# Audio attention: hi/lo evacuation of the turned probabilities from PSUM, with clean-up of the unit-bank helper and an unused semaphore

A Trainium2 kernel in raw Bass, reviewed for correctness before it was run.

## The reference

~~~python
import numpy as np
import jax
import jax.numpy as jnp
def _softmax(x, axis=-1):
    return jax.nn.softmax(x, axis=axis)
def _gelu(x):
    return jax.nn.gelu(x, approximate=True)
def _silu(x):
    return jax.nn.silu(x)
def _sigmoid(x):
    return jax.nn.sigmoid(x)
def _layernorm(x, axis=-1, eps=1e-05):
    m = jnp.mean(x, axis=axis, keepdims=True)
    v = jnp.var(x, axis=axis, keepdims=True)
    return (x - m) / jnp.sqrt(v + eps)
def _scatter_add(tgt, idx, src, axis=0):
    return tgt.at[idx].add(src)
def _segment_sum(src, seg, n):
    return jax.ops.segment_sum(src, seg, n)
kernel_name = 'mk_xattn_seq_d2_seqx_r8_e5b3ff'
def setup_inputs(seed: int=0):
    np.random.seed(seed)
    _w = jnp.asarray
    def _rec_inputs():
        import jax
        import jax.numpy as jnp
        _rk = jax.random.key(seed)
        x = -0.0005207 + 1.001 * jax.random.normal(jax.random.fold_in(_rk, 1), (8, 56, 256), jnp.float32)
        _lenS = 56 - jax.random.randint(jax.random.fold_in(_rk, 7), (8,), 0, max(1, 56 // 4) + 1, jnp.int32)
        _lenS2 = 1500 - jax.random.randint(jax.random.fold_in(_rk, 8), (8,), 0, max(1, 1500 // 4) + 1, jnp.int32)
        _ctx_2048P = jax.random.normal(jax.random.fold_in(_rk, 11), (8, 16, 256), jnp.float32)
        _ctx_2048c = jax.random.dirichlet(jax.random.fold_in(_rk, 511), 0.3 * jnp.ones((16,), jnp.float32), (8, 1500))
        _ctx_2048t = jnp.einsum('bsk,bkd->bsd', _ctx_2048c, _ctx_2048P)
        _ctx_2048t = _ctx_2048t * jax.lax.rsqrt(jnp.mean(jnp.square(_ctx_2048t)) + 1e-12) * 0.953939
        ctx_2048 = 2.81802e-05 + 1.00001 * (_ctx_2048t + 0.3 * jax.random.normal(jax.random.fold_in(_rk, 611), (8, 1500, 256), jnp.float32))
        _validS = jnp.arange(56)[None, :] < _lenS[:, None]
        _validS2 = jnp.arange(1500)[None, :] < _lenS2[:, None]
        _causal = jnp.tril(jnp.ones((56, 56), dtype=bool))
        mask_BxS2_bf1 = jnp.ones((8, 1500), dtype=bool)
        return (x, ctx_2048, mask_BxS2_bf1)
    x, ctx_2048, mask_BxS2_bf1 = _rec_inputs()
    def _L0_xattn_setup():
        import jax, jax.numpy as jnp
        import numpy as np
        B, Q, S1, S2 = (4, 32, 256, 256)
        D, H, K, F = (256, 16, 128, 1024)
        LN_EPS = 1e-05
        def _layer_norm(x, scale, offset):
            mu = jnp.mean(x, axis=-1, keepdims=True)
            var = jnp.var(x, axis=-1, keepdims=True)
            return (x - mu) * jax.lax.rsqrt(var + LN_EPS) * scale + offset
        def _cross_attention(q_in, kv_in, wq, bq, wk, bk, wv, bv, wo, bo, bias_k, bias_v):
            b, q_len, _ = q_in.shape
            t = kv_in.shape[1]
            qh = (q_in @ wq + bq).reshape(b, q_len, H, K)
            kh = (kv_in @ wk + bk).reshape(b, t, H, K)
            vh = (kv_in @ wv + bv).reshape(b, t, H, K)
            kh = jnp.concatenate([kh, jnp.broadcast_to(bias_k, (b, 1, H, K))], axis=1)
            vh = jnp.concatenate([vh, jnp.broadcast_to(bias_v, (b, 1, H, K))], axis=1)
            scale = jnp.sqrt(jnp.asarray(K, q_in.dtype))
            logits = jnp.einsum('bqhk,bthk->bhqt', qh, kh) / scale
            weights = jax.nn.softmax(logits, axis=-1)
            ctx = jnp.einsum('bhqt,bthk->bqhk', weights, vh).reshape(b, q_len, H * K)
            return ctx @ wo + bo
        def _forward(x, xf_1, xf_2, ln1_scale, ln1_offset, wq1, bq1, wk1, bk1, wv1, bv1, wo1, bo1, bias_k1, bias_v1, ln2_scale, ln2_offset, wq2, bq2, wk2, bk2, wv2, bv2, wo2, bo2, bias_k2, bias_v2, ln_mlp_scale, ln_mlp_offset, w_fc1, b_fc1, w_fc2, b_fc2):
            res = x
            h = _layer_norm(x, ln1_scale, ln1_offset)
            x = res + _cross_attention(h, xf_1, wq1, bq1, wk1, bk1, wv1, bv1, wo1, bo1, bias_k1, bias_v1)
            res = x
            h = _layer_norm(x, ln2_scale, ln2_offset)
            x = res + _cross_attention(h, xf_2, wq2, bq2, wk2, bk2, wv2, bv2, wo2, bo2, bias_k2, bias_v2)
            h = _layer_norm(x, ln_mlp_scale, ln_mlp_offset)
            h = jax.nn.gelu(h @ w_fc1 + b_fc1, approximate=False) @ w_fc2 + b_fc2
            return x + h
        key = jax.random.key(seed)
        ks = iter(jax.random.split(key, 64))
        def rn(shape, s=0.02):
            return jax.random.normal(next(ks), shape, jnp.float32) * s
        inp = {'x': rn((B, Q, D), 1.0), 'xf_1': rn((B, S1, D), 1.0), 'xf_2': rn((B, S2, D), 1.0)}
        for i in (1, 2):
            inp[f'ln{i}_scale'] = jnp.ones((D,), jnp.float32)
            inp[f'ln{i}_offset'] = jnp.zeros((D,), jnp.float32)
            inp[f'wq{i}'] = rn((D, H * K))
            inp[f'bq{i}'] = jnp.zeros((H * K,), jnp.float32)
            inp[f'wk{i}'] = rn((D, H * K))
            inp[f'bk{i}'] = jnp.zeros((H * K,), jnp.float32)
            inp[f'wv{i}'] = rn((D, H * K))
            inp[f'bv{i}'] = jnp.zeros((H * K,), jnp.float32)
            inp[f'wo{i}'] = rn((H * K, D))
            inp[f'bo{i}'] = jnp.zeros((D,), jnp.float32)
            inp[f'bias_k{i}'] = rn((1, 1, H, K))
            inp[f'bias_v{i}'] = rn((1, 1, H, K))
        inp['ln_mlp_scale'] = jnp.ones((D,), jnp.float32)
        inp['ln_mlp_offset'] = jnp.zeros((D,), jnp.float32)
        inp['w_fc1'] = rn((D, F))
        inp['b_fc1'] = jnp.zeros((F,), jnp.float32)
        inp['w_fc2'] = rn((F, D))
        inp['b_fc2'] = jnp.zeros((D,), jnp.float32)
        return inp
    _L0_xattn_all = _L0_xattn_setup()
    _L0_xattn_in = {k: v for k, v in _L0_xattn_all.items() if k in ('ln1_scale', 'ln1_offset', 'wq1', 'bq1', 'wk1', 'bk1', 'wv1', 'bv1', 'wo1', 'bo1', 'bias_k1', 'bias_v1', 'ln2_scale', 'ln2_offset', 'wq2', 'bq2', 'wk2', 'bk2', 'wv2', 'bv2', 'wo2', 'bo2', 'bias_k2', 'bias_v2', 'ln_mlp_scale', 'ln_mlp_offset', 'w_fc1', 'b_fc1', 'w_fc2', 'b_fc2')}
    del _L0_xattn_all
    def _L1_xattn_setup():
        import jax, jax.numpy as jnp
        import numpy as np
        HIDDEN = 256
        HEADS = 16
        HEAD_DIM = HIDDEN // HEADS
        LN_EPS = 1e-05
        GATE_INIT = 0.5
        def _layer_norm(x, gamma, beta):
            mu = jnp.mean(x, axis=-1, keepdims=True)
            var = jnp.mean(jnp.square(x - mu), axis=-1, keepdims=True)
            return (x - mu) * jax.lax.rsqrt(var + LN_EPS) * gamma + beta
        key = jax.random.key(seed)
        ks = jax.random.split(key, 8)
        B, T_TEXT, T_AUDIO = (4, 256, 1500)
        s = 0.02
        return {'hidden_states': jax.random.normal(ks[0], (B, T_TEXT, HIDDEN), jnp.float32), 'audio_kv': jax.random.normal(ks[1], (B, T_AUDIO, HIDDEN), jnp.float32), 'audio_attention_mask': jnp.ones((B, T_AUDIO), dtype=bool), 'Wq': jax.random.normal(ks[2], (HIDDEN, HIDDEN), jnp.float32) * s, 'Wk': jax.random.normal(ks[3], (HIDDEN, HIDDEN), jnp.float32) * s, 'Wv': jax.random.normal(ks[4], (HIDDEN, HIDDEN), jnp.float32) * s, 'Wo': jax.random.normal(ks[5], (HIDDEN, HIDDEN), jnp.float32) * s, 'ln_gamma': jnp.ones((HIDDEN,), jnp.float32), 'ln_beta': jnp.zeros((HIDDEN,), jnp.float32), 'gate': jnp.array([GATE_INIT], jnp.float32)}
    _L1_xattn_all = _L1_xattn_setup()
    _L1_xattn_in = {k: v for k, v in _L1_xattn_all.items() if k in ('Wq', 'Wk', 'Wv', 'Wo', 'ln_gamma', 'ln_beta', 'gate')}
    del _L1_xattn_all
    return {'x': x, 'ctx_2048': ctx_2048, 'mask_BxS2_bf1': mask_BxS2_bf1, 'L0_xattn_ln1_scale': _L0_xattn_in['ln1_scale'], 'L0_xattn_ln1_offset': _L0_xattn_in['ln1_offset'], 'L0_xattn_wq1': _L0_xattn_in['wq1'], 'L0_xattn_bq1': _L0_xattn_in['bq1'], 'L0_xattn_wk1': _L0_xattn_in['wk1'], 'L0_xattn_bk1': _L0_xattn_in['bk1'], 'L0_xattn_wv1': _L0_xattn_in['wv1'], 'L0_xattn_bv1': _L0_xattn_in['bv1'], 'L0_xattn_wo1': _L0_xattn_in['wo1'], 'L0_xattn_bo1': _L0_xattn_in['bo1'], 'L0_xattn_bias_k1': _L0_xattn_in['bias_k1'], 'L0_xattn_bias_v1': _L0_xattn_in['bias_v1'], 'L0_xattn_ln2_scale': _L0_xattn_in['ln2_scale'], 'L0_xattn_ln2_offset': _L0_xattn_in['ln2_offset'], 'L0_xattn_wq2': _L0_xattn_in['wq2'], 'L0_xattn_bq2': _L0_xattn_in['bq2'], 'L0_xattn_wk2': _L0_xattn_in['wk2'], 'L0_xattn_bk2': _L0_xattn_in['bk2'], 'L0_xattn_wv2': _L0_xattn_in['wv2'], 'L0_xattn_bv2': _L0_xattn_in['bv2'], 'L0_xattn_wo2': _L0_xattn_in['wo2'], 'L0_xattn_bo2': _L0_xattn_in['bo2'], 'L0_xattn_bias_k2': _L0_xattn_in['bias_k2'], 'L0_xattn_bias_v2': _L0_xattn_in['bias_v2'], 'L0_xattn_ln_mlp_scale': _L0_xattn_in['ln_mlp_scale'], 'L0_xattn_ln_mlp_offset': _L0_xattn_in['ln_mlp_offset'], 'L0_xattn_w_fc1': _L0_xattn_in['w_fc1'], 'L0_xattn_b_fc1': _L0_xattn_in['b_fc1'], 'L0_xattn_w_fc2': _L0_xattn_in['w_fc2'], 'L0_xattn_b_fc2': _L0_xattn_in['b_fc2'], 'L1_xattn_Wq': _L1_xattn_in['Wq'], 'L1_xattn_Wk': _L1_xattn_in['Wk'], 'L1_xattn_Wv': _L1_xattn_in['Wv'], 'L1_xattn_Wo': _L1_xattn_in['Wo'], 'L1_xattn_ln_gamma': _L1_xattn_in['ln_gamma'], 'L1_xattn_ln_beta': _L1_xattn_in['ln_beta'], 'L1_xattn_gate': _L1_xattn_in['gate']}
def reference(x, ctx_2048, mask_BxS2_bf1, L0_xattn_ln1_scale, L0_xattn_ln1_offset, L0_xattn_wq1, L0_xattn_bq1, L0_xattn_wk1, L0_xattn_bk1, L0_xattn_wv1, L0_xattn_bv1, L0_xattn_wo1, L0_xattn_bo1, L0_xattn_bias_k1, L0_xattn_bias_v1, L0_xattn_ln2_scale, L0_xattn_ln2_offset, L0_xattn_wq2, L0_xattn_bq2, L0_xattn_wk2, L0_xattn_bk2, L0_xattn_wv2, L0_xattn_bv2, L0_xattn_wo2, L0_xattn_bo2, L0_xattn_bias_k2, L0_xattn_bias_v2, L0_xattn_ln_mlp_scale, L0_xattn_ln_mlp_offset, L0_xattn_w_fc1, L0_xattn_b_fc1, L0_xattn_w_fc2, L0_xattn_b_fc2, L1_xattn_Wq, L1_xattn_Wk, L1_xattn_Wv, L1_xattn_Wo, L1_xattn_ln_gamma, L1_xattn_ln_beta, L1_xattn_gate):
    import jax
    import jax.numpy as jnp
    def _L0_xattn_ref(x, xf_1, xf_2, ln1_scale, ln1_offset, wq1, bq1, wk1, bk1, wv1, bv1, wo1, bo1, bias_k1, bias_v1, ln2_scale, ln2_offset, wq2, bq2, wk2, bk2, wv2, bv2, wo2, bo2, bias_k2, bias_v2, ln_mlp_scale, ln_mlp_offset, w_fc1, b_fc1, w_fc2, b_fc2):
        import jax, jax.numpy as jnp
        import numpy as np
        B, Q, S1, S2 = (4, 32, 256, 256)
        D, H, K, F = (256, 16, 128, 1024)
        LN_EPS = 1e-05
        def _layer_norm(x, scale, offset):
            mu = jnp.mean(x, axis=-1, keepdims=True)
            var = jnp.var(x, axis=-1, keepdims=True)
            return (x - mu) * jax.lax.rsqrt(var + LN_EPS) * scale + offset
        def _cross_attention(q_in, kv_in, wq, bq, wk, bk, wv, bv, wo, bo, bias_k, bias_v):
            b, q_len, _ = q_in.shape
            t = kv_in.shape[1]
            qh = (q_in @ wq + bq).reshape(b, q_len, H, K)
            kh = (kv_in @ wk + bk).reshape(b, t, H, K)
            vh = (kv_in @ wv + bv).reshape(b, t, H, K)
            kh = jnp.concatenate([kh, jnp.broadcast_to(bias_k, (b, 1, H, K))], axis=1)
            vh = jnp.concatenate([vh, jnp.broadcast_to(bias_v, (b, 1, H, K))], axis=1)
            scale = jnp.sqrt(jnp.asarray(K, q_in.dtype))
            logits = jnp.einsum('bqhk,bthk->bhqt', qh, kh) / scale
            weights = jax.nn.softmax(logits, axis=-1)
            ctx = jnp.einsum('bhqt,bthk->bqhk', weights, vh).reshape(b, q_len, H * K)
            return ctx @ wo + bo
        def _forward(x, xf_1, xf_2, ln1_scale, ln1_offset, wq1, bq1, wk1, bk1, wv1, bv1, wo1, bo1, bias_k1, bias_v1, ln2_scale, ln2_offset, wq2, bq2, wk2, bk2, wv2, bv2, wo2, bo2, bias_k2, bias_v2, ln_mlp_scale, ln_mlp_offset, w_fc1, b_fc1, w_fc2, b_fc2):
            res = x
            h = _layer_norm(x, ln1_scale, ln1_offset)
            x = res + _cross_attention(h, xf_1, wq1, bq1, wk1, bk1, wv1, bv1, wo1, bo1, bias_k1, bias_v1)
            res = x
            h = _layer_norm(x, ln2_scale, ln2_offset)
            x = res + _cross_attention(h, xf_2, wq2, bq2, wk2, bk2, wv2, bv2, wo2, bo2, bias_k2, bias_v2)
            h = _layer_norm(x, ln_mlp_scale, ln_mlp_offset)
            h = jax.nn.gelu(h @ w_fc1 + b_fc1, approximate=False) @ w_fc2 + b_fc2
            return x + h
        return _forward(x, xf_1, xf_2, ln1_scale, ln1_offset, wq1, bq1, wk1, bk1, wv1, bv1, wo1, bo1, bias_k1, bias_v1, ln2_scale, ln2_offset, wq2, bq2, wk2, bk2, wv2, bv2, wo2, bo2, bias_k2, bias_v2, ln_mlp_scale, ln_mlp_offset, w_fc1, b_fc1, w_fc2, b_fc2)
    def _L1_xattn_ref(hidden_states, audio_kv, audio_attention_mask, Wq, Wk, Wv, Wo, ln_gamma, ln_beta, gate):
        import jax, jax.numpy as jnp
        import numpy as np
        HIDDEN = 256
        HEADS = 16
        HEAD_DIM = HIDDEN // HEADS
        LN_EPS = 1e-05
        GATE_INIT = 0.5
        def _layer_norm(x, gamma, beta):
            mu = jnp.mean(x, axis=-1, keepdims=True)
            var = jnp.mean(jnp.square(x - mu), axis=-1, keepdims=True)
            return (x - mu) * jax.lax.rsqrt(var + LN_EPS) * gamma + beta
        B, Tt, D = hidden_states.shape
        Ta = audio_kv.shape[1]
        scale = HEAD_DIM ** (-0.5)
        a = _layer_norm(audio_kv, ln_gamma, ln_beta)
        Q = (hidden_states @ Wq.T).reshape(B, Tt, HEADS, HEAD_DIM).transpose(0, 2, 1, 3)
        K = (a @ Wk.T).reshape(B, Ta, HEADS, HEAD_DIM).transpose(0, 2, 1, 3)
        V = (a @ Wv.T).reshape(B, Ta, HEADS, HEAD_DIM).transpose(0, 2, 1, 3)
        scores = jnp.einsum('bhtd,bhsd->bhts', Q, K) * scale
        mask = audio_attention_mask[:, None, None, :]
        scores = jnp.where(mask, scores, jnp.float32(-jnp.inf))
        attn = jax.nn.softmax(scores, axis=-1)
        out = jnp.einsum('bhts,bhsd->bhtd', attn, V)
        out = out.transpose(0, 2, 1, 3).reshape(B, Tt, D)
        out = out @ Wo.T
        return hidden_states + jnp.tanh(gate) * out
    x = _L0_xattn_ref(x, ctx_2048, ctx_2048, L0_xattn_ln1_scale, L0_xattn_ln1_offset, L0_xattn_wq1, L0_xattn_bq1, L0_xattn_wk1, L0_xattn_bk1, L0_xattn_wv1, L0_xattn_bv1, L0_xattn_wo1, L0_xattn_bo1, L0_xattn_bias_k1, L0_xattn_bias_v1, L0_xattn_ln2_scale, L0_xattn_ln2_offset, L0_xattn_wq2, L0_xattn_bq2, L0_xattn_wk2, L0_xattn_bk2, L0_xattn_wv2, L0_xattn_bv2, L0_xattn_wo2, L0_xattn_bo2, L0_xattn_bias_k2, L0_xattn_bias_v2, L0_xattn_ln_mlp_scale, L0_xattn_ln_mlp_offset, L0_xattn_w_fc1, L0_xattn_b_fc1, L0_xattn_w_fc2, L0_xattn_b_fc2)
    x = _L1_xattn_ref(x, ctx_2048, mask_BxS2_bf1, L1_xattn_Wq, L1_xattn_Wk, L1_xattn_Wv, L1_xattn_Wo, L1_xattn_ln_gamma, L1_xattn_ln_beta, L1_xattn_gate)
    return x
_drawn_inputs = setup_inputs
def setup_inputs(seed=0):
    import zlib
    import numpy as np
    out = dict(_drawn_inputs(seed))
    spreads = {'L0_xattn_ln1_scale': (1.0, 0.6),
     'L0_xattn_ln1_offset': (0.0, 0.8),
     'L0_xattn_bq1': (0.0, 0.8),
     'L0_xattn_bk1': (0.0, 2.0),
     'L0_xattn_bv1': (0.0, 0.1),
     'L0_xattn_bo1': (0.0, 0.1),
     'L0_xattn_ln2_scale': (1.0, 0.6),
     'L0_xattn_ln2_offset': (0.0, 0.8),
     'L0_xattn_bq2': (0.0, 0.8),
     'L0_xattn_bk2': (0.0, 2.0),
     'L0_xattn_bv2': (0.0, 0.1),
     'L0_xattn_bo2': (0.0, 0.1),
     'L0_xattn_ln_mlp_scale': (1.0, 0.6),
     'L0_xattn_ln_mlp_offset': (0.0, 0.694),
     'L0_xattn_b_fc1': (0.0, 0.1),
     'L0_xattn_b_fc2': (0.0, 0.1),
     'L1_xattn_ln_gamma': (1.0, 0.6),
     'L1_xattn_ln_beta': (0.0, 0.8)}
    factors = {'L0_xattn_wq1': 8.0,
     'L0_xattn_wk1': 8.0,
     'L0_xattn_bias_k1': 64.0,
     'L0_xattn_bias_v1': 64.0,
     'L0_xattn_wq2': 8.0,
     'L0_xattn_wk2': 8.0,
     'L0_xattn_bias_k2': 64.0,
     'L0_xattn_bias_v2': 64.0,
     'L1_xattn_Wq': 8.0,
     'L1_xattn_Wk': 8.0}
    for name, (base, spread) in spreads.items():
        noise = np.random.default_rng([zlib.crc32(name.encode()), seed]).standard_normal(out[name].shape)
        drawn = base * np.exp(spread * noise) if base else spread * noise
        out[name] = jnp.asarray(drawn.astype(out[name].dtype))
    for name, factor in factors.items():
        out[name] = (out[name] * factor).astype(out[name].dtype)
    return out
~~~

## The kernel before

This version passed the check below.

Parts that the change does not touch are left out, as marked.

~~~python
from contextlib import ExitStack
import concourse.bass as bass
from concourse import mybir
ALU = mybir.AluOpType
ACT = mybir.ActivationFunctionType
F32 = mybir.dt.float32
F16 = mybir.dt.float16
BF16 = mybir.dt.bfloat16
U8 = mybir.dt.uint8
AX_X = mybir.AxisListType.X
B, Q, D, T, H, F = 8, 56, 256, 1500, 16, 1024
P = 128
DC = D // P
NQ = B * Q
R = H * Q
RT = R // P
NT = -(-T // P)
TC = NT * P
LAST = T - (NT - 1) * P
TILES = B * RT
QP = NQ // 4
NB = 3
CW = T // NB
TPB = NT // NB
HPC = 4
WCH = H // HPC
L = 3
KD = 128
KA = D // H
HA = P // KA
HA_ACT = 5
AR = HA * Q
APAD = 4 * P
W_SCALE = 64.0
TOK_SCALE = 16.0
GROUP_A = 4
PIECES = 4
JP = NT // PIECES
EPS = 1e-5
QK_SCALE = KD ** -0.5 / W_SCALE ** 2
PROB_SCALE = 4096.0
UP = 2.0 ** 14
LAG = 2
MASKED = 1e30
FC = F // P
PACK = {}
# ... lines 47 to 55 left out
NPACK = _at
def build(nc, x_t, ctx_nat, ctx_t, mask, pack, vrows, a_scale, a_offset, gate, wq, wk, wv, wo, w1, w2, scratch, out):
    es = ExitStack()
    with es:
        def sb(name, shape, dt=F32):
            return es.enter_context(nc.sbuf_tensor(name, shape, dt))
        def sem(name):
            return es.enter_context(nc.semaphore(name))
# ... lines 64 to 71 left out
        arena = sb("arena", [P, probT_bytes // 4])
        probT = arena[:, :].bitcast(F16).rearrange("p (s j r) -> p s j r", s=2, j=NT)
        prob = sb("prob", [P, 2, T + 4])
        WSL = DC * HPC * P
# ... lines 76 to 118 left out
        rsum = sb("rsum", [P, 2, 2])
        stats = sb("stats", [P, B, NT, 6])
        mu = sb("mu", [P, B * NT])
        rstd = sb("rstd", [P, B * NT])
        stt = sb("stt", [P, 2, B * NT])
        mrb = sb("mrb", [P, 2, NT])
        a_sc = sb("a_sc", [P, D])
        a_of = sb("a_of", [P, D])
        mask8 = sb("mask8", [P, T], U8)
        anym = sb("anym", [P, 4])
        tg = sb("tg", [P, 2])
        flat = qc[:, :, :].rearrange("p b n -> p (b n)")
        n0 = B * 2 * DC * APAD // 2
        qbd = flat[:, 0:n0].bitcast(F16).rearrange("p (b s c r) -> p b s c r", b=B, s=2, c=DC)
        keyT = flat[:, n0:n0 + 2 * DC * T].bitcast(F16).rearrange("p (i s c t) -> p i s c t", i=2, s=2, c=DC)
        aT = ctxT[:, 0, :, :, :]
        spare = ctxT[:, 1, :, :, :].rearrange("p s c t -> p (s c t)")
        wkv = spare[:, 0:4 * DC * D].rearrange("p (w s c e) -> p w s c e", w=2, s=2, c=DC)
        wqo = spare[:, 4 * DC * D:8 * DC * D].bitcast(F32).rearrange("p (w c e) -> p w c e", w=2, c=DC)
        attnT = small[:, 0:DC * NQ].rearrange("p (c n) -> p c n", c=DC)
        picked = small[:, DC * NQ:DC * NQ + AR]
        qhl = small[:, 2 * NQ:4 * NQ].bitcast(F16).rearrange("p (m s n) -> p m s n", m=2, s=2)
        hm = sb("hm", [P, HA])
        hms = sb("hms", [P, HA])
        S = [es.enter_context(nc.psum_tensor(f"S{i}", [P, 512], F32)) for i in range(NB)]
        TB = [es.enter_context(nc.psum_tensor(f"TB{i}", [P, 512], F32)) for i in range(2)]
        PV = [es.enter_context(nc.psum_tensor(f"PV{i}", [P, 512], F32)) for i in range(2)]
        M = es.enter_context(nc.psum_tensor("M", [P, 512], F32))
        QB = [S[0], S[1], PV[0], PV[1]]
        rs = S[0][:, 8:8 + NQ]
        in_x = sem("in_x")
        in_aud = sem("in_aud")
        in_pack = sem("in_pack")
        passed = sem("passed")
        w_full = [sem(f"w_full{k}") for k in range(4)]
        stage_full = [sem(f"stage_full{k}") for k in range(4)]
        stage_free = sem("stage_free")
        mask_full = sem("mask_full")
        mask_ready = sem("mask_ready")
        const_ready = sem("const_ready")
        bkd_ready = sem("bkd_ready")
        bvd_ready = sem("bvd_ready")
        bvm_ready = sem("bvm_ready")
        mean_ready = sem("mean_ready")
        xc_ready = sem("xc_ready")
        sq_ready = sem("sq_ready")
        var_ready = sem("var_ready")
        std_ready = sem("std_ready")
        rs_ready = sem("rs_ready")
        xn_ready = sem("xn_ready")
        h_ready = sem("h_ready")
        x_ready = sem("x_ready")
        q_mm = sem("q_mm")
        qp_mm = sem("qp_mm")
        qp_hi = sem("qp_hi")
        qp_lo = sem("qp_lo")
        tok_scores = sem("tok_scores")
        tok_ready = sem("tok_ready")
        tokrow_full = [sem(f"tokrow_full{k}") for k in range(2)]
        split_hi = sem("split_hi")
        norm_step = sem("norm_step")
        a_ready = sem("a_ready")
        m_mm = sem("m_mm")
        m_hi = sem("m_hi")
        m_lo = sem("m_lo")
        w_hi = sem("w_hi")
        w_lo = sem("w_lo")
# ... lines 186 to 200 left out
        turned = sem("turned")
        pt_hi = sem("pt_hi")
        pt_lo = sem("pt_lo")
        pv_done = sem("pv_done")
        avg_ready = sem("avg_ready")
# ... lines 206 to 248 left out
        def slot_uses(l, b, natural):
            return 2 * B * l + 2 * b + (2 if natural else 1) if l < 2 else 4 * B + b + 1
        chunks = []
        W_Q, W_O = [], []
        for l in range(2):
            W_Q.append(len(chunks))
            for n in range(2 * WCH):
                chunks.append(((wq, wk)[n % 2][l][n // 2], (qp_mm, DC * (H * l + HPC * (n // 2 + 1)))))
            W_O.append(len(chunks))
            for n in range(2 * WCH):
                chunks.append(((wv, wo)[n % 2][l][n // 2], (wo_mm, H * l + HPC * (n // 2 + 1))))
        W_KV = len(chunks)
        chunks += [(wk[2], None), (wv[2], None)]
        W_M = len(chunks)
        chunks += [((w1, w2)[n % 2][n // 2], ((f1_mm, f2_mm)[n % 2], 4 * (n // 2 + 1))) for n in range(4)]
        def split_of(i):
            n = i // 2
            w = chunks[n][0].shape[1] // 2
            part = slice(i % 2 * w, (i % 2 + 1) * w)
            if W_KV <= n < W_M:
                to = [wkv[:, n - W_KV, s, :, :].rearrange("p c e -> p (c e)")[:, part] for s in range(2)]
            else:
                to = [w16[:, n % 4, s, part] for s in range(2)]
            return [wring[:, n % 4, part]] + to
        UB = [M, PV[1]]
        NFILL = PIECES * DC
        NKU = DC * NB
        NVU = NT // 2
        MU = NFILL + NKU + NVU
        UNITS = [[0, 1], [2, 3, 4], [8, 9, 5], [6, 10, 7], [11, 12, 14], [13, 15, 16], [17, 18, 19]]
        SEQ = [u for units in UNITS for u in units]
        UNITS_AT = [[SEQ.index(u) for u in units] for units in UNITS]
        EARLY_STEPS = 3
        EARLY = sum(len(units) for units in UNITS[:EARLY_STEPS])
        HEAD_UNITS = {6: 0, 7: 1, 8: 2, 9: 3, 11: 4, 12: 5, 13: 6, 14: 7}
        LN_UNITS = [[8, 9], [10, 11], [12], list(range(13, MU))]
        MLP_UNITS = list(range(EARLY))
        def unit_of(b, at):
            early = isinstance(b, int) and (b == 0 or (b == 1 and at < EARLY))
            banks = [M, S[1]] if early else UB
            return (at if isinstance(b, int) and b == 0 else SEQ[at]), banks[at % 2]
        def units_at(l, s, first, last):
            return [] if l < 2 or last or (first and s < EARLY_STEPS) else UNITS_AT[s]
        def unit_out(b, par, at, half):
            u, bank = unit_of(b, at)
            if u < NFILL + NKU:
                n, m = divmod(u - NFILL, DC)
                return keyT[:, par, half, m, n * CW:(n + 1) * CW], bank[:, 0:CW]
            c = 2 * (u - NFILL - NKU)
            return nat[:, par, half, c:c + 2, :].rearrange("p j d -> p (j d)"), bank[:, :]
        def turn_bank(tpar, f, spare):
            return (TB + PV)[f] if spare else TB[(3 * tpar + f) % 2]
        def has_spare(s, first):
            return int(first and 1 <= s < GROUP_A)
        def col(name, c):
            a = PACK[name] + c
            return pk[:, a:a + 1]
        def apart(eng):
            eng.sem_inc(passed, 1)
        SETS = ((S[0], S[1], S[2]), (TB[0], TB[1], M))
        def width(c):
            return LAST if c == NT - 1 else P
        def slots(body):
            for b in range(B):
                body(b, b % 2, b == 0, b == B - 1)
        def pv_part(s):
            if s == 0:
                return (0, 2, 3, 1)
            if s <= 3:
                return (1, s - 1, 3, 1)
            return (0, s - 5, 3, 0) if s > 4 else None
        def group(grp):
            return slice(grp * AR, (grp + 1) * AR), NT * 3
        block = es.enter_context(nc.Block())
        @block.sync
        def _(sp):
            def weights(lo, hi):
                for n in range(lo, hi):
                    if n >= 4:
                        sp.wait_ge(w_lo, 2 * (n - 3))
                    src = chunks[n][0]
                    sp.dma_start(wring[:, n % 4, 0:src.shape[1]], src).then_inc(w_full[n % 4], 16)
            def piece(l, b, k, natural):
                if l < 2:
                    n = 8 * (B * l + b) + (4 if natural else 0) + k
                    if n >= 4:
                        sp.wait_ge(stage_free, n - 3)
                    if B * l + b > B and not natural:
                        sp.wait_ge(stats_done, 4 * (b - 1) + k + 1)
                elif b == 0:
                    sp.wait_ge(stage_free, 16 * B + k - 3)
                    sp.wait_ge(stats_done, 4 * (B - 1) + k + 1)
                else:
                    sp.wait_ge(m_mm, MU * (b - 1) + SEQ.index(DC * k + DC - 1) + 1)
                if natural:
                    src = ctx_nat[b, :, k * JP * D:(k + 1) * JP * D]
                    dst = stage[:, k, :]
                else:
                    w = T * DC // PIECES
                    src = ctx_t[b, :, k * w:(k + 1) * w]
                    dst = stageT[:, k, :]
                sp.dma_start(dst, src).then_inc(stage_full[k], 16)
            def token_row(l, b):
                g = B * l + b
# ... lines 353 to 436 left out
        def _(pool):
# ... lines 438 to 449 left out
            for l in range(2):
                for i in range(2):
                    src = bkd16[:, l, i, :].unsqueeze(2).broadcast_to([P, H, H])
                    ins = nc.gpsimd.affine_select(out=bkm[:, l, i, :, :], in_=src, compare_op=ALU.is_equal, fill=0.0,
                                                  base=0, pattern=[[1, H], [-1, H]], channel_multiplier=0)
                ins.then_inc(const_ready, 1)
            def split(g, natural):
# ... lines 457 to 463 left out
                for k in range(PIECES):
                    pool.wait_ge(stage_full[k], 16 * slot_uses(l, b, natural))
                    if natural:
                        src = stageN[:, k, :, :]
                        hi, lo = (nat[:, par, i, k * JP:(k + 1) * JP, :] for i in range(2))
                    else:
                        w = T * DC // PIECES
                        src = stageT[:, k, :]
                        hi, lo = (ctxT[:, par, i, k * w // T, (k * w) % T:(k * w) % T + w] for i in range(2))
                    nc.gpsimd.tensor_copy(hi, src).then_inc(split_hi, 1)
                    pool.wait_ge(split_hi, 8 * g + (4 if natural else 0) + k + 1)
                    nc.gpsimd.tensor_tensor(lo, src, hi, ALU.subtract).then_inc(stage_free, 1)
            link(nc.gpsimd.memset(hm[:, :], 1.0))
            link(nc.gpsimd.affine_select(out=hm[:, :], in_=hm[:, :], compare_op=ALU.is_ge, fill=0.0, base=0,
# ... lines 478 to 481 left out
            def normalise(b):
# ... lines 483 to 485 left out
                base = 9 * b
                for i, src in enumerate((mu, rstd)):
                    ins = nc.gpsimd.tensor_copy(mrb[:, i, :], src[:, b * NT:(b + 1) * NT])
                ins.then_inc(norm_step, 1)
                pool.wait_ge(norm_step, base + 1)
                for k in range(PIECES):
                    pool.wait_ge(stage_full[k], 16 * slot_uses(2, b, True))
                    for j in range(JP):
                        c = k * JP + j
                        ins = nc.gpsimd.tensor_scalar(stageN[:, k, j, :], stageN[:, k, j, :], mrb[:, 0, c:c + 1],
                                                      mrb[:, 1, c:c + 1], ALU.subtract, ALU.mult)
                    ins.then_inc(norm_step, 1)
                    pool.wait_ge(norm_step, base + 2 + 2 * k)
# ... lines 499 to 520 left out
        def _(pe):
# ... lines 522 to 544 left out
            PASSES = ((0, 0), (0, 1), (1, 0))
# ... lines 546 to 634 left out
            def audio_scores(b, s, par, first):
# ... lines 636 to 638 left out
                if s == 0:
                    pe.wait_ge(m_lo, MU * b + SEQ.index(NFILL + NKU - 1) + 1)
                for c in range(NB):
                    if first and s == 0 and c == 1:
                        pe.wait_ge(m_lo, MU + EARLY)
                    if not (first and s == 0):
                        pe.wait_ge(max_part, 3 * t + c - 2)
# ... lines 646 to 654 left out
            def turn(t, tpar, f, spare):
# ... lines 656 to 658 left out
                if n >= 1:
                    pe.wait_ge(pt_lo, n)
                bank = turn_bank(tpar, f, spare)
                for j in range(TPB):
# ... lines 663 to 666 left out
                ins.then_inc(turned, 1)
            def average(b, par, grp, lo, hi):
                rows, _ = group(grp)
                if lo == 0 and grp == 0:
                    pe.wait_ge(m_lo, MU * b + MU)
                for m in range(lo, hi):
                    j, i = divmod(m, 3)
                    w = width(j)
                    if i == 0 and j % TPB == 0:
                        pe.wait_ge(pt_lo, 3 * (RT * b + (GROUP_A if grp == 0 else RT)) - 2 + j // TPB)
                    pi, ci = ((0, 0), (1, 0), (0, 1))[i]
                    if m == 0 and not (b == 0 and grp == 0):
# ... lines 679 to 838 left out
        def _(act):
# ... lines 840 to 859 left out
            def weights_high(i):
                n = i // 2
                act.wait_ge(w_full[n % 4], 16 * (n // 4 + 1))
                if n >= 4 and not W_KV <= n < W_M and chunks[n - 4][1]:
                    act.wait_ge(*chunks[n - 4][1])
                raw, hi, _ = split_of(i)
                nc.scalar.activation(hi, raw, ACT.Copy, scale=W_SCALE).then_inc(w_hi, 1)
            def query_projection(l):
                for h in range(H + 1):
# ... lines 869 to 876 left out
                    if h > 0:
                        for c in range(DC):
# ... lines 879 to 881 left out
                            nc.scalar.activation(o, QB[n % 4][:, 0:NQ].rearrange("p (b q) -> p b q", b=B),
                                                 ACT.Copy, scale=QK_SCALE).then_inc(qp_hi, 1)
                table(ACT.Exp)
                act.wait_ge(tok_scores, l + 1)
                nc.scalar.activation(tok_hl[:, 0, :], M[0:H, 0:NQ], ACT.Copy, scale=QK_SCALE).then_inc(tok_hi, 1)
            def exponentiate(l, t, c):
                i = t % 2
                w = CW + 1 if c == NB - 1 else CW
                if c == 0:
                    act.wait_ge(negmax_ready, t + 1)
# ... lines 892 to 895 left out
            def probs_high(t):
                i = t % 2
                act.wait_ge(exp_done, 3 * t + 3)
                if t >= 2:
                    act.wait_ge(pt_full[i], 16 * (t // 2))
                nc.scalar.activation(ph[:, i, 0:T], prob[:, i, 0:T], ACT.Copy, scale=UP).then_inc(ph_hi, 1)
            def average_high(t):
                i = t % 2
                act.wait_ge(pv_done, t + 1)
                act.wait_ge(scale_ready, t + 1)
                if t >= 2:
                    act.wait_ge(av_full[i], 16 * (t // 2))
                nc.scalar.activation(av[:, i, 0:D], PV[i][:, 0:D], ACT.Copy, scale=rsc[:, t % 4, 1:2]).then_inc(av_hi, 1)
            def attention(l):
                for x in range(TILES + LAG + 1):
                    t = TILES * l + x
                    if x > LAG:
                        average_high(t - LAG - 1)
                    if x < TILES:
                        for c in range(NB):
                            exponentiate(l, t, c)
                        probs_high(t)
                    if x == TILES:
                        for i in range(2):
                            act.wait_ge(pt_full[i], 16 * (TILES // 2) * (l + 1))
                        for i in range(4):
                            weights_high(2 * W_O[l] + i)
                act.wait_ge(tok_turned, l + 1)
                nc.scalar.activation(tokT, S[0][0:TILES, 0:P], ACT.Copy).then_inc(tok_moved, 1)
            def audio_exponentiate(t, c):
                i = t % 2
                if c == 0:
                    act.wait_ge(negmax_ready, t + 1)
                o = prob[:, i, c * CW:(c + 1) * CW]
                nc.scalar.activation(o, o, ACT.Exp, bias=nmax[:, i, :],
                                     accum_out=sum3[:, i, c:c + 1]).then_inc(exp_done, 1)
            def high_half(b, t, tp, s, f, fresh, spare=0):
                act.wait_ge(turned, 3 * t + f + 1)
                if f == 0 and not fresh and s in (0, RT // 2):
                    act.wait_ge(pv_done, 2 * TILES + 2 * b - 2 + (1 if s == 0 else 2))
                src = turn_bank(tp, f, spare)
                for rows, n in ((P, TPB),) if f < NB - 1 else ((P, TPB - 1), (LAST, TPB)):
                    j0 = 0 if rows == P else TPB - 1
                    ins = nc.scalar.activation(probT[0:rows, 0, f * TPB + j0:f * TPB + n, s * P:(s + 1) * P],
                                               src[0:rows, j0 * P:n * P].rearrange("p (j r) -> p j r", r=P), ACT.Copy)
                ins.then_inc(pt_hi, 1)
            def move_average(b, grp):
                n = 2 * b + grp + 1
                act.wait_ge(pv_done, 2 * TILES + n)
                if n > 1:
                    act.wait_ge(avg_ready, n - 1)
                nc.scalar.activation(picked, PV[0][:, 0:AR], ACT.Copy).then_inc(avg_moved, 1)
            def unit_high(b, par, at):
                u, bank = unit_of(b, at)
                act.wait_ge(m_mm, MU * b + at + 1)
                if u < NFILL:
                    k, c = divmod(u, DC)
                    o, src, scale = aT[:, 0, c, k * JP * P:(k + 1) * JP * P], bank[:, 0:JP * P], 1.0
                else:
                    o, src = unit_out(b, par, at, 0)
                    scale = 1.0 / W_SCALE
                nc.scalar.activation(o, src, ACT.Copy, scale=scale).then_inc(m_hi, 1)
            def mask_row(b, par):
                act.wait_ge(mask_full, 16 * b + 16)
                nc.scalar.activation(maskb[:, par, :], mask8[:, :], ACT.Copy, accum_out=anym[:, 0:1])\
                    .then_inc(mask_sum, 1)
            def mask_addend(b, par):
                act.wait_ge(mask_term, 4 * b + 4)
                nc.scalar.activation(maskb[:, par, :], mask8[:, :], ACT.Identity, scale=MASKED,
                                     bias=anym[:, 3:4]).then_inc(mask_ready, 1)
            def audio_attention():
                def body(b, par, first, last):
                    t0 = RT * b
                    for s in range(RT):
                        prev = s > 0 or not first
                        tp = RT * par + s - 1 if s > 0 else RT * (1 - par) + RT - 1
                        ps = (s - 1) % RT
                        units = units_at(2, s, first, last)
                        for f in range(NB):
                            if prev and f < 2:
                                high_half(b - (s == 0), t0 + s - 1, tp, ps, f, first, has_spare(s, first))
# ... lines 977 to 988 left out
                    if last:
                        for f in range(NB):
                            high_half(b, t0 + RT - 1, RT * par + RT - 1, RT - 1, f, False)
                            if f == 1:
# ... lines 993 to 995 left out
            def output_projection(l):
                act.wait_ge(tok_in, 16 * (l + 1))
                nc.scalar.activation(ptok_hl[:, 0, :], ptok, ACT.Copy, scale=TOK_SCALE).then_inc(ptok_hi, 1)
                for h in range(H):
                    act.wait_ge(ah_mm, H * l + h + 1)
# ... lines 1001 to 1048 left out
            for m in range(DC):
                act.wait_ge(aq_mm, m + 1)
                nc.scalar.activation(qhl[:, m, 0, :], TB[m][:, 0:NQ], ACT.Copy, scale=KA ** -0.5).then_inc(aq_hi, 1)
            for m in range(DC):
                act.wait_ge(aq_hi, m + 1)
                for j in range(HA_ACT):
                    r0 = j * Q + m * (APAD - AR)
                    ins = nc.scalar.activation(qbd[:, :, 0, m, r0:r0 + Q],
                                               qhl[:, m, 0, :].rearrange("p (b q) -> p b q", b=B), ACT.Copy,
                                               scale=hm[:, j:j + 1])
                ins.then_inc(qbd_ready, 1)
            audio_attention()
        @block.vector
        def _(dve):
            def layer_norm(n, fill=lambda at: None):
                dve.wait_ge(mean_ready, n + 1)
                for c in range(DC):
                    ins = nc.vector.tensor_tensor(xc[:, c, :], xT[:, c, :], S[2][:, 0:NQ], ALU.subtract)
                    ins.then_inc(xc_ready, 1)
                dve.wait_ge(sq_part, n + 1)
# ... lines 1069 to 1077 left out
                for c in range(DC):
                    dve.wait_ge(h_hi, DC * n + c + 1)
                    nc.vector.scalar_tensor_tensor(hT[:, 1, c, :], xc[:, c, :], col(f"ln_offset{n}", c),
                                                   hT[:, 0, c, :], ALU.add, ALU.subtract).then_inc(h_ready, 1)
                fill(2)
            def weights_low(i):
                dve.wait_ge(w_hi, i + 1)
                raw, hi, lo = split_of(i)
                nc.vector.scalar_tensor_tensor(lo, raw, W_SCALE, hi, ALU.mult, ALU.subtract).then_inc(w_lo, 1)
            def head_low(h, ready, n, bias, done):
                dve.wait_ge(ready, n)
                nc.vector.scalar_tensor_tensor(hring[:, h % 4, 1, :], TB[h % 2][:, 0:NQ], bias, hring[:, h % 4, 0, :],
                                               ALU.add, ALU.subtract).then_inc(done, 1)
            def query_projection(l):
                for h in range(H + 1):
# ... lines 1093 to 1096 left out
                    if h > 0:
                        for c in range(DC):
                            n = DC * (H * l + h - 1) + c
                            dve.wait_ge(qp_hi, n + 1)
                            hi, lo = (qs16[:, :, i, c, (h - 1) * Q:h * Q] for i in range(2))
                            nc.vector.scalar_tensor_tensor(
                                lo, QB[n % 4][:, 0:NQ].rearrange("p (b q) -> p b q", b=B), QK_SCALE, hi,
                                ALU.mult, ALU.subtract).then_inc(qp_lo, 1)
                dve.wait_ge(tok_hi, l + 1)
                nc.vector.scalar_tensor_tensor(tok_hl[:, 1, :], M[0:H, 0:NQ], QK_SCALE, tok_hl[:, 0, :],
                                               ALU.mult, ALU.subtract).then_inc(tok_ready, 1)
                for c in range(DC):
                    ins = nc.vector.tensor_scalar(xT[:, c, :], xT[:, c, :], col(f"bo{l}", c), None, ALU.add)
                ins.then_inc(x_biased, 1)
            def average_low(t):
                i = t % 2
                dve.wait_ge(av_hi, t + 1)
                nc.vector.scalar_tensor_tensor(av[:, i, D:2 * D], PV[i][:, 0:D], rsc[:, t % 4, 1:2], av[:, i, 0:D],
                                               ALU.mult, ALU.subtract).then_inc(av_lo, 1)
            def ln_link(ins, n):
                ins.then_inc(ln_step, 1)
                dve.wait_ge(ln_step, n)
            def context_variance():
                dve.wait_ge(stats_done, 4 * B)
                st = stats[:, :, :, :].rearrange("p b j n -> p (b j) n")
                ln_link(nc.vector.tensor_tensor(mu[:, :], st[:, :, 1], st[:, :, 4], ALU.add), 1)
                ln_link(nc.vector.tensor_tensor(stt[:, 1, :], st[:, :, 1], st[:, :, 4], ALU.subtract), 2)
                ln_link(nc.vector.tensor_tensor(stt[:, 0, :], st[:, :, 2], st[:, :, 5], ALU.add), 3)
                ln_link(nc.vector.scalar_tensor_tensor(stt[:, 1, :], stt[:, 1, :], D / 4.0, stt[:, 1, :],
# ... lines 1126 to 1130 left out
            def output_projection(l):
                dve.wait_ge(ptok_hi, l + 1)
                nc.vector.scalar_tensor_tensor(ptok_hl[:, 1, :], ptok, TOK_SCALE, ptok_hl[:, 0, :],
                                               ALU.mult, ALU.subtract).then_inc(ptok_ready, 1)
                for h in range(H):
                    head_low(h, ah_hi, H * l + h + 1, col(("bv", l), h), ah_lo)
# ... lines 1137 to 1144 left out
            def maximum(t, c):
                w = CW + 1 if c == NB - 1 else CW
                dve.wait_ge(score_ready, 3 * t + c + 1)
                nc.vector.tensor_reduce(mx3[:, t % 2, c:c + 1], SETS[t % 2][c][:, 0:w], AX_X, ALU.max)\
# ... lines 1149 to 1158 left out
            def row_maximum(t):
                i = t % 2
                dve.wait_ge(max_part, 3 * t + 3)
                nc.vector.tensor_reduce(nmax[:, i, :], mx3[:, i, 0:NB], AX_X, ALU.max, negate=True)\
                    .then_inc(negmax_ready, 1)
            def total(t):
                dve.wait_ge(exp_done, 3 * t + 3)
                nc.vector.tensor_reduce(rsum[:, t % 2, 0:1], sum3[:, t % 2, 0:NB], AX_X, ALU.add).then_inc(sum_ready, 1)
            def inverse(t):
                dve.wait_ge(sum_ready, t + 1)
                nc.vector.reciprocal(rsc[:, t % 4, 0:1], rsum[:, t % 2, 0:1]).then_inc(rinv_ready, 1)
            def scales(t):
                dve.wait_ge(rinv_ready, t + 1)
                nc.vector.tensor_scalar(rsc[:, t % 4, 1:2], rsc[:, t % 4, 0:1], 1.0 / UP, None, ALU.mult)\
                    .then_inc(scale_ready, 1)
                nc.vector.tensor_tensor(ptokc[:, t % TILES:t % TILES + 1], prob[:, t % 2, T:T + 1], rsc[:, t % 4, 0:1],
                                        ALU.mult).then_inc(ptok_done, 1)
            def probs_low(t):
                i = t % 2
                dve.wait_ge(ph_hi, t + 1)
                nc.vector.scalar_tensor_tensor(ph[:, i, TC:TC + T], prob[:, i, 0:T], UP, ph[:, i, 0:T],
                                               ALU.mult, ALU.subtract).then_inc(ph_lo, 1)
            def normalise(t):
                i = t % 2
                n = t - 2 * TILES
                dve.wait_ge(exp_done, 3 * t + 3)
                nc.vector.tensor_reduce(rsum[:, i, 0:1], sum3[:, i, 0:NB], AX_X, ALU.add).then_inc(sum_ready, 1)
                dve.wait_ge(sum_ready, t + 1)
                nc.vector.reciprocal(rsum[:, i, 1:2], rsum[:, i, 0:1]).then_inc(rsum_ready, 1)
                dve.wait_ge(rsum_ready, n + 1)
                nc.vector.tensor_scalar(prob[:, i, 0:T], prob[:, i, 0:T], rsum[:, i, 1:2], PROB_SCALE,
                                        ALU.mult, ALU.mult).then_inc(probs_ready, 1)
            def low_half(t, tp, s, f, spare=0):
                dve.wait_ge(pt_hi, 3 * t + f + 1)
                src = turn_bank(tp, f, spare)
                for rows, n in ((P, TPB),) if f < NB - 1 else ((P, TPB - 1), (LAST, TPB)):
                    j0 = 0 if rows == P else TPB - 1
                    hi, lo = (probT[0:rows, i, f * TPB + j0:f * TPB + n, s * P:(s + 1) * P] for i in range(2))
                    ins = nc.vector.tensor_tensor(lo, src[0:rows, j0 * P:n * P].rearrange("p (j r) -> p j r", r=P), hi,
                                                  ALU.subtract)
                ins.then_inc(pt_lo, 1)
            def unit_low(b, par, at):
                u, bank = unit_of(b, at)
                dve.wait_ge(m_hi, MU * b + at + 1)
                if u < NFILL:
                    k, c = divmod(u, DC)
                    hi, lo = (aT[:, i, c, k * JP * P:(k + 1) * JP * P] for i in range(2))
                    nc.vector.tensor_tensor(lo, bank[:, 0:JP * P], hi, ALU.subtract).then_inc(m_lo, 1)
                else:
                    hi, src = unit_out(b, par, at, 0)
                    lo, _ = unit_out(b, par, at, 1)
                    nc.vector.scalar_tensor_tensor(lo, src, 1.0 / W_SCALE, hi, ALU.mult, ALU.subtract)\
                        .then_inc(m_lo, 1)
            def pick_average(b, grp):
                n = 2 * b + grp + 1
                heads = picked.rearrange("p (h q) -> p h q", h=HA)
                dve.wait_ge(avg_moved, n)
                nc.vector.tensor_tensor(heads, heads, hms[:, :].unsqueeze(2).broadcast_to([P, HA, Q]), ALU.mult)\
                    .then_inc(picked_ready, 1)
                dve.wait_ge(picked_ready, n)
                nc.vector.tensor_reduce(attnT[:, grp, b * Q:(b + 1) * Q], heads.rearrange("p h q -> p q h"),
                                        AX_X, ALU.add).then_inc(avg_ready, 1)
            def context_stats(b, k):
                dve.wait_ge(stage_full[k], 16 * slot_uses(1, b, True))
                for j in range(JP):
                    ins = nc.vector.bn_stats(stats[:, b, k * JP + j, :], stageN[:, k, j, :])
                ins.then_inc(stats_done, 1)
            def mask_term_of(b):
                dve.wait_ge(mask_sum, b + 1)
                base = 4 * b
                nc.vector.tensor_scalar(anym[:, 1:2], anym[:, 0:1], 1.0, 1.0, ALU.min, ALU.subtract)\
                    .then_inc(mask_term, 1)
                dve.wait_ge(mask_term, base + 1)
                nc.vector.tensor_scalar(anym[:, 2:3], anym[:, 1:2], 3.0e38, 4.0, ALU.mult, ALU.mult)\
# ... lines 1233 to 1262 left out
            def audio_attention():
                def body(b, par, first, last):
                    t0 = RT * b
                    for s in range(RT):
                        prev = s > 0 or not first
                        tp = RT * par + s - 1 if s > 0 else RT * (1 - par) + RT - 1
                        units = units_at(2, s, first, last)
                        if s == 0:
                            dve.wait_ge(mask_ready, b + 1)
                        for c in range(NB):
                            audio_maximum(2 * TILES + t0 + s, c, par)
                        row_maximum(2 * TILES + t0 + s)
# ... lines 1275 to 1288 left out
                    if last:
                        for f in range(NB):
                            low_half(t0 + RT - 1, RT * par + RT - 1, RT - 1, f)
                        pick_average(b, 0)
# ... lines 1293 to 1307 left out
            for l in range(2):
                a, c = PACK["bias_k", l], PACK["bk", l]
                ins = nc.vector.tensor_tensor(bkd[:, l, :], pk[:, a:a + H], pk[:, c:c + H], ALU.subtract)
            nc.vector.tensor_tensor(bvd[:, :, :], vr[:, :, 0, :], vr[:, :, 1, :], ALU.subtract).then_inc(bd_step, 1)
            dve.wait_ge(bd_step, 1)
            nc.vector.tensor_scalar(bkd16[:, :, 0, :], bkd[:, :, :], W_SCALE, None, ALU.mult)
# ... lines 1314 to 1316 left out
            nc.vector.scalar_tensor_tensor(bkd16[:, :, 1, :], bkd[:, :, :], W_SCALE, bkd16[:, :, 0, :],
                                           ALU.mult, ALU.subtract).then_inc(bkd_ready, 1)
            nc.vector.scalar_tensor_tensor(bvd16[:, :, 1, :], bvd[:, :, :], W_SCALE / TOK_SCALE, bvd16[:, :, 0, :],
                                           ALU.mult, ALU.subtract).then_inc(bvd_ready, 1)
            layer_norm(0, lambda at: [weights_low(2 * W_Q[0] + i) for i in range(4) if at == 0])
            for l in range(2):
# ... lines 1323 to 1347 left out
            for f in range(FC):
# ... lines 1349 to 1353 left out
                nc.vector.tensor_tensor(hring[:, f % 4, 1, :], hid[:, f % 2, :], hring[:, f % 4, 0, :],
                                        ALU.subtract).then_inc(f1_lo, 1)
                if f > 0:
                    unit_low(1, 1, MLP_UNITS[f - 1])
# ... lines 1358 to 1367 left out
            for m in range(DC):
                dve.wait_ge(aq_hi, m + 1)
                nc.vector.scalar_tensor_tensor(qhl[:, m, 1, :], TB[m][:, 0:NQ], KA ** -0.5, qhl[:, m, 0, :],
                                               ALU.mult, ALU.subtract).then_inc(aq_lo, 1)
            for m in range(DC):
                dve.wait_ge(aq_lo, m + 1)
# ... lines 1374 to 1384 left out
def kernel(**inputs):
# ... lines 1386 to 1426 left out
    for name, v in arrays.items():
        v = np.ascontiguousarray(v)
        feed[f"in_{name}_dram"] = v
        args[name] = nc.dram_tensor(f"in_{name}_dram", v.shape, mybir.dt.from_np(v.dtype), kind="ExternalInput").ap()
    out = nc.dram_tensor("out_0_dram", (P, DC, NQ), F32, kind="ExternalOutput").ap()
    args["scratch"] = nc.dram_tensor("scratch_dram", (B * R,), F32).ap()
# ... lines 1433 to 1438 left out
~~~

## The change

The two halves of each turned probability bank are now moved with one instruction per engine. ScalarE writes the fp16 high half and VectorE the residual low half over all 128 partitions and all four 128-column blocks, so the last bank no longer needs separate instructions for its 92-row block. The averaging matmuls already limit themselves to `width(j)` rows, so the extra rows of the last block are padding. The unused `passed` semaphore, its `apart` helper and the `isinstance` tests in `unit_of` are dropped.

~~~diff
--- before.py
+++ after.py
@@ -148,9 +148,8 @@
         rs = S[0][:, 8:8 + NQ]
         in_x = sem("in_x")
         in_aud = sem("in_aud")
         in_pack = sem("in_pack")
-        passed = sem("passed")
         w_full = [sem(f"w_full{k}") for k in range(4)]
         stage_full = [sem(f"stage_full{k}") for k in range(4)]
         stage_free = sem("stage_free")
         mask_full = sem("mask_full")
@@ -283,11 +282,11 @@
         HEAD_UNITS = {6: 0, 7: 1, 8: 2, 9: 3, 11: 4, 12: 5, 13: 6, 14: 7}
         LN_UNITS = [[8, 9], [10, 11], [12], list(range(13, MU))]
         MLP_UNITS = list(range(EARLY))
         def unit_of(b, at):
-            early = isinstance(b, int) and (b == 0 or (b == 1 and at < EARLY))
+            early = (b == 0 or (b == 1 and at < EARLY))
             banks = [M, S[1]] if early else UB
-            return (at if isinstance(b, int) and b == 0 else SEQ[at]), banks[at % 2]
+            return (at if b == 0 else SEQ[at]), banks[at % 2]
         def units_at(l, s, first, last):
             return [] if l < 2 or last or (first and s < EARLY_STEPS) else UNITS_AT[s]
         def unit_out(b, par, at, half):
             u, bank = unit_of(b, at)
@@ -302,10 +301,8 @@
             return int(first and 1 <= s < GROUP_A)
         def col(name, c):
             a = PACK[name] + c
             return pk[:, a:a + 1]
-        def apart(eng):
-            eng.sem_inc(passed, 1)
         SETS = ((S[0], S[1], S[2]), (TB[0], TB[1], M))
         def width(c):
             return LAST if c == NT - 1 else P
         def slots(body):
@@ -933,13 +930,10 @@
                 act.wait_ge(turned, 3 * t + f + 1)
                 if f == 0 and not fresh and s in (0, RT // 2):
                     act.wait_ge(pv_done, 2 * TILES + 2 * b - 2 + (1 if s == 0 else 2))
                 src = turn_bank(tp, f, spare)
-                for rows, n in ((P, TPB),) if f < NB - 1 else ((P, TPB - 1), (LAST, TPB)):
-                    j0 = 0 if rows == P else TPB - 1
-                    ins = nc.scalar.activation(probT[0:rows, 0, f * TPB + j0:f * TPB + n, s * P:(s + 1) * P],
-                                               src[0:rows, j0 * P:n * P].rearrange("p (j r) -> p j r", r=P), ACT.Copy)
-                ins.then_inc(pt_hi, 1)
+                nc.scalar.activation(probT[:, 0, f * TPB:(f + 1) * TPB, s * P:(s + 1) * P],
+                                     src[:, :].rearrange("p (j r) -> p j r", r=P), ACT.Copy).then_inc(pt_hi, 1)
             def move_average(b, grp):
                 n = 2 * b + grp + 1
                 act.wait_ge(pv_done, 2 * TILES + n)
                 if n > 1:
@@ -1190,14 +1184,11 @@
                                         ALU.mult, ALU.mult).then_inc(probs_ready, 1)
             def low_half(t, tp, s, f, spare=0):
                 dve.wait_ge(pt_hi, 3 * t + f + 1)
                 src = turn_bank(tp, f, spare)
-                for rows, n in ((P, TPB),) if f < NB - 1 else ((P, TPB - 1), (LAST, TPB)):
-                    j0 = 0 if rows == P else TPB - 1
-                    hi, lo = (probT[0:rows, i, f * TPB + j0:f * TPB + n, s * P:(s + 1) * P] for i in range(2))
-                    ins = nc.vector.tensor_tensor(lo, src[0:rows, j0 * P:n * P].rearrange("p (j r) -> p j r", r=P), hi,
-                                                  ALU.subtract)
-                ins.then_inc(pt_lo, 1)
+                hi, lo = (probT[:, i, f * TPB:(f + 1) * TPB, s * P:(s + 1) * P] for i in range(2))
+                nc.vector.tensor_tensor(lo, src[:, :].rearrange("p (j r) -> p j r", r=P), hi, ALU.subtract)\
+                    .then_inc(pt_lo, 1)
             def unit_low(b, par, at):
                 u, bank = unit_of(b, at)
                 dve.wait_ge(m_hi, MU * b + at + 1)
                 if u < NFILL:
~~~

## The check

The check is the build for the chip, then a run in the instruction-level simulator with its race detector on. The run must end, and the outputs must be finite and agree with the reference within bounds. The ways it can end:

A. it passes
B. a data race: two accesses to the same memory (SBUF, PSUM or DRAM) that nothing orders, a PSUM bank conflict among them
C. a semaphore race: a wait that different increments can meet, or an increment or clear that is not ordered with a wait and can change what the wait sees
D. deadlock or hang: instructions wait on each other for ever, whether the build finds the cycle, the simulator stops, or the run times out
E. NaN or inf turns up in an output or on the way
F. wrong values: finite, but they differ from the reference by more than the check allows
G. a read of memory that was never written or still holds another tile's data, or an access out of bounds
H. the build refuses the kernel: no space, an operand or instruction that the hardware rules do not allow, or a check of the builder such as low-precision accumulation
I. the chip stops the program with an error

## The review, before the run

**Constants.** T=1500, so NT=12, LAST=1500−1408=92, NB=3, TPB=4, RT=7, NQ=448 and AR=448. Only bank f=2, block j=3 changes behaviour. Its PSUM columns 384..511 are now read on 128 partitions instead of 92.

**What PE writes there.** The body of `turn` is left out and unchanged. The old consumers stopped at LAST, and `prob` holds only T+4=1504 columns per slot, so chunk 11 (1408..1535) cannot be turned at full width. Partitions 92..127 of columns 384..511 are therefore taken as not written by the f=2 turn. The new read sees whatever the bank held before.

**Ordinary case.** `turn_bank` returns `TB[(3 * tpar + f) % 2]`. For f=2 this is the same bank as f=0 of the same tile: TB[0] for even `tpar`, TB[1] for odd. The f=0 turn filled all 128 partitions and 512 columns. The extra rows hold stale, finite probabilities of at most 4096, which is safe in fp16.

**Spare case.** In the first batch, `has_spare` is 1 for s=1,2,3. The bank is then `(TB + PV)[f]`, so f=2 is PV[0], and f=0 did not fill that bank. The visible uses of PV[0] are:
- `QB[n % 4][:, 0:NQ]`: columns 0..447.
- `PV[i][:, 0:D]` in layers 0 and 1: columns 0..255.
- `PV[0][:, 0:AR]`: columns 0..447, and later.

The full-width users, the `nat` units through `bank[:, :]`, take M, S[1] or PV[1], never PV[0]. No visible instruction writes PV[0][92:128, 448:512] before tile 0 is evacuated. The new `src[:, :]` reads those 36 partitions by 64 columns first in `high_half`, then in `low_half`. The simulator has NaN there. A full-bank writer or memset in the left-out lines would be the only rescue, and the old code needed none.

**Does it reach the output?** `average` uses `w = width(j)`, so rows 92..127 of chunk 11 in `probT` should not enter a matmul. Final values would be right, and the failure lies in the read itself and in the NaN it stores in `probT`. Columns 384..447 of the same rows hold older projection results. Those could exceed fp16 range when copied without scaling.

**Ordering.** ScalarE still waits `turned >= 3*t+f+1`, VectorE waits `pt_hi >= 3*t+f+1`, and PE waits `pt_lo` before refilling a bank. The extra partitions belong to a bank already guarded as a whole by these waits, so no new PSUM collision appears.

**Counts.** The old loop incremented only on its final instruction. The new form increments once per (t, f), so the totals of `pt_hi` and `pt_lo` are unchanged. It also removes an earlier instruction that carried no increment.

**probT reuse.** The f=0 wait on `pv_done` at s=0 and s=3 covers all later f of that half. The new rows of chunk 11 should have no reader in `average`.

**Shapes and dtypes.** `src[:, :]` as (4, 128) matches `probT[:, i, 4f:4f+4, s*128:(s+1)*128]`. Each instruction has one PSUM input. Outputs are fp16 in SBUF, and 4f+4 ≤ 12 stays in bounds.

**Clean-up.** `b == 0 or (b == 1 and at < EARLY)` gives the same result for the integer b that `slots` and the fixed unit calls supply. `apart` and `passed` have no visible caller; a call in a left-out line would be a NameError at build.

**Least trust.** The f=2 spare read of PV[0], columns 448..511 on partitions 92..127. It could be reported as a read of unwritten memory or as a NaN on the way. It would pass if only the outputs are judged or if hidden code fills the bank.

A 0.25, B 0.02, C 0.01, D 0.01, E 0.25, F 0.02, G 0.41, H 0.02, I 0.01

Forecast: G.

## The result

The version read memory that it had not written, or went out of bounds.

~~~text
RuntimeError: Attempt to read data for psum tensor PV0 (id: 6) accessed memory that's partially uninitialized
~~~

## The repair

A later version passed the same check. Against the failing version:

~~~diff
--- before.py
+++ after.py
@@ -1289,18 +1289,20 @@
                     dve.wait_ge(x_biased, l + 1)
                 else:
                     dve.wait_ge(tg_ready, 1)
                 for c in range(DC):
                     sc = W_SCALE ** -2 if l < 2 else tg[:, 1:2]
                     if l == 2:
                         dve.wait_ge(wo_mm, 2 * H + c + 1)
                     nc.vector.scalar_tensor_tensor(xT[:, c, :], PV[c][:, 0:NQ], sc, xT[:, c, :],
                                                    ALU.mult, ALU.add).then_inc(x_ready, 1)
+            for bank in PV:
+                nc.vector.memset(bank[:, NQ:], 0.0)
             dve.wait_ge(in_pack, 32)
             for l in range(2):
                 a, c = PACK["bias_k", l], PACK["bk", l]
                 ins = nc.vector.tensor_tensor(bkd[:, l, :], pk[:, a:a + H], pk[:, c:c + H], ALU.subtract)
             nc.vector.tensor_tensor(bvd[:, :, :], vr[:, :, 0, :], vr[:, :, 1, :], ALU.subtract).then_inc(bd_step, 1)
             dve.wait_ge(bd_step, 1)
             nc.vector.tensor_scalar(bkd16[:, :, 0, :], bkd[:, :, :], W_SCALE, None, ALU.mult)
             nc.vector.tensor_scalar(bvd16[:, :, 0, :], bvd[:, :, :], W_SCALE / TOK_SCALE, None, ALU.mult)\
                 .then_inc(bd_step, 1)
~~~

## Why

**The fault.** The change replaced a row-limited evacuation with a full-bank one. The old loop `for rows, n in ((P, TPB),) if f < NB - 1 else ((P, TPB - 1), (LAST, TPB)):` read block j=3 of f=2 on only LAST = 1500 − 11·128 = 92 partitions. The new `src[:, :].rearrange("p (j r) -> p j r", r=P)` reads 128 partitions by 512 columns for every f, in `high_half` and again in `low_half`.

What the last turn writes did not change. Its body is left out, but `prob` holds T+4 columns per slot, so chunk 11 has 92 token rows to turn. Partitions 92..127 of columns 384..511 are therefore whatever the bank held before.

**Why PV0 is the bank named.** `turn_bank` is `return (TB + PV)[f] if spare else TB[(3 * tpar + f) % 2]`. Without `spare`, f=2 falls on the same TB bank as f=0 of that tile, which filled the bank. With `spare`, f=2 is index 2 of TB + PV, which is PV[0], and f=0 has gone to TB[0].

`has_spare(s, first)` is 1 in the first batch for s = 1, 2, 3. At s=1 the tile is 0. The call for f=2 lies in left-out lines, but the bank in the message fits this path.

**Why only partially uninitialized.** The earlier uses of PV[0] that are printed stop at column 447: `QB[n % 4][:, 0:NQ]` and `PV[c][:, 0:NQ]` with NQ=448, and `PV[i][:, 0:D]` with D=256. By these uses, 36 partitions by columns 448..511 had never been written. The simulator refuses a read that takes in PSUM bytes which nothing has written, as its message says. `low_half` waits on `pt_hi`, which `high_half` increments, so ScalarE's read should be the one stopped. The message names no engine and no trip.

**The repair.** `for bank in PV:` with `nc.vector.memset(bank[:, NQ:], 0.0)` stands ahead of the first wait printed in the vector stream. It writes columns 448..511 of both banks on all partitions, which includes the unwritten area. The later version passed with only this added. That confirms that nothing outside those columns was missing.

By the `(TB + PV)[f]` indexing with f < 3, PV[1] is never reached, so its memset is not needed for this read.

**Cure or silence.** It is a real cure of the read: the wide instructions stay and now see defined, finite data. The values are padding. `average` takes `w = width(j)`, which is 92 for chunk 11, so those rows of `probT` should not enter the result. The matmul that uses `w` is left out.

The removal of `passed` and `apart`, and the shorter `unit_of`, have nothing to do with the failure: the repair leaves all of them as changed.

**Not settled.** The printed lines do not show what orders the memset before PE's first write to PV. It precedes the vector engine's own `h_ready` increments in that queue, and the check passed. The version before had the row-limited loop and no such memset in its printed lines, and it passed.

## On a chip

Probably no harm. By the Trainium skill's page "PSUM — Partial Sum Buffer", nothing resets PSUM data within a process, so the read would return 0.0 or an earlier kernel's leftovers without an error. Those values land in `probT` rows that `w = width(j)` should keep out of the averaging matmul; the matmul line itself is not printed and no chip run is shown.

## The review in hindsight

The review was right, down to the bank. Its rectangle, "PV[0][92:128, 448:512]", fits the message and the columns of the repair, though neither names the partitions. The deciding step was to resolve `turn_bank` for f=2 in both cases. It closed the TB case because f=0 fills the same bank, and left the spare case open because f=0 goes elsewhere. It then listed the visible uses of PV[0] by their last column.

It also judged correctly that the read itself would fail. Its view that the output was not at stake fits the later pass, though the failing run gave no output to compare.

One weakness is the split of 0.25 to E. It reasoned "The simulator has NaN there" and left open which report would come first. The simulator refuses a read of unwritten PSUM, as the message shows, before a NaN can be stored in `probT`, so G deserved most of that share. The 0.25 for a pass was a fair allowance for a full-bank writer in the left-out lines.

## What to carry to other kernels

When two partial instructions are merged into one full-tile instruction, the reads grow too: list the added partitions and columns, and find an earlier write for each of them. Do this for every buffer a bank-selecting helper can return, since a rotation that reuses a filled bank can be safe while a spare bank used in the first trips is not. If the added area is padding that no later instruction uses, an early memset over its unwritten part can make the wide read defined, as in the passing version here. Check as well what orders that memset against other engines' accesses to the same PSUM bank.
